# A change to a kernel

A Trainium2 kernel in raw Bass. Each change is traced through the code before it is run; then its result is given, and at the end why.

## The inputs

From the reference program:

~~~python
kernel_name = 'mk_conv_preact_d1_conv_nchw256_efd0a5'
_drawn_inputs = setup_inputs
def setup_inputs(seed: int = 0):
    np.random.seed(seed)
    _w = jnp.asarray
    def _rec_inputs():
        import jax
        import jax.numpy as jnp
        _gk = jax.random.key(seed)
        x = -0.0003957 + 1 * jax.random.normal(jax.random.fold_in(_gk, 1), (16, 256, 56, 56), jnp.float32)
        return x
    x = _rec_inputs()
    def _L0_conv_setup():
        import jax, jax.numpy as jnp
        import numpy as np
        OFFSETS8 = ((0, 1), (0, -1), (1, 0), (-1, 0), (1, 1), (1, -1), (-1, 1), (-1, -1))
        DIRS = 8
        key = jax.random.key(seed)
        k1, k2, k3, k4 = jax.random.split(key, 4)
        B, C, H, W = (16, 256, 56, 56)
        x = jax.random.normal(k1, (B, C, H, W), dtype=jnp.float32)
        dw_weight = jax.random.normal(k2, (C, 1, 3, 3), dtype=jnp.float32) * 0.1
        pw_weight = jax.random.normal(k3, (DIRS * C, C), dtype=jnp.float32) * 0.05
        pw_bias = jax.random.normal(k4, (DIRS * C,), dtype=jnp.float32) * 0.01
        return {'x': x, 'dw_weight': dw_weight, 'pw_weight': pw_weight, 'pw_bias': pw_bias}
    _L0_conv_all = _L0_conv_setup()
    _L0_conv_in = {k: v for k, v in _L0_conv_all.items() if k in ('dw_weight', 'pw_weight', 'pw_bias', )}
    del _L0_conv_all
    return {
        "x": x,
        "L0_conv_dw_weight": _L0_conv_in["dw_weight"],
        "L0_conv_pw_weight": _L0_conv_in["pw_weight"],
        "L0_conv_pw_bias": _L0_conv_in["pw_bias"],
    }
def setup_inputs(seed=0):
    import zlib
    import numpy as np
    out = dict(_drawn_inputs(seed))
    spreads = {}
    factors = {}
    for name, (base, spread) in spreads.items():
        noise = np.random.default_rng([zlib.crc32(name.encode()), seed]).standard_normal(out[name].shape)
        drawn = base * np.exp(spread * noise) if base else spread * noise
        out[name] = jnp.asarray(drawn.astype(out[name].dtype))
    for name, factor in factors.items():
        out[name] = (out[name] * factor).astype(out[name].dtype)
    return out
~~~

## The kernel

This version passes the check below. Parts that the changes do not touch are left out, as marked.

~~~python
import concourse.bass as bass
from concourse import mybir
from contextlib import ExitStack
import itertools
def preact_directional_conv(nc, x, pw_t, pw_b, dw, out):
    F32, F32R = mybir.dt.float32, mybir.dt.float32r
    ALU, ACT, AX = mybir.AluOpType, mybir.ActivationFunctionType, mybir.AxisListType
    P = 128
    B, C, H, W = x.shape
    HALVES = C // P
    DIRS = 8
    ROWS = 8
    TILES = H // ROWS
    PX = ROWS * W
    HP, WP = H + 2, W + 2
    TR = ROWS + 2
    PLANE = HP * WP
    GROUP = 8
    EPS = 1e-5
    STEPS = 2 * TILES
    BODIES = B // 2
    BANK = 512
    SLICES = 2
    SROWS = H // SLICES
    UP, DOWN, NEG = 0, 4, slice(1, 4)
    PAIRS = ((1, 5), (2, 6), (3, 7), (0, 4))
    GX_ROW = (1, 0, 2)
    NP = len(PAIRS)
    UNITS = HALVES * NP
    TAPS = 9
    CENTER = TAPS // 2
    TAPS_DVE = tuple(t for t in range(TAPS) if t != CENTER)
    NT = len(TAPS_DVE)
    CSTEPS = TILES
    SINGLE = CSTEPS - 1
    XROWS = 2 * TR
    H_SLOT = (0, 1, 2, 3, 0, 1, 2, 3, 1, 0, 2, 1, 3, 2)
    H_SLOTS = 4
    FIELD_AT = (0, 1, 2, 3, 1, 2, 3)
    FIELD_FRESH = (0, 4)
    GXR, GXW = 4 * ROWS + 2, W + 1
    GYR, GYW = 4 * ROWS + 1, W
    assert len(FIELD_AT) == TILES and len(H_SLOT) == STEPS
    UNITS_BODY = STEPS * UNITS
    MAP_GROUPS = 3
    CONV_BANK = 2 * MAP_GROUPS
    GROUPS = [q % MAP_GROUPS for q in range(UNITS_BODY - 4)] + [0, 1, 0, 2]
# ... lines 48 to 54 left out
    out_dst = out.rearrange("b (g p) h w -> b p g (h w)", p=P)
    x_all, out_all = x.rearrange("b c h w -> b c (h w)"), out.rearrange("b c h w -> b c (h w)")
    ctx = ExitStack()
    with ctx:
        def sb(name, shape, dt=F32):
            return ctx.enter_context(nc.sbuf_tensor(name, shape, dt))
        def sem(name):
            return ctx.enter_context(nc.semaphore(name))
        def window(base, dims):
            return bass.AP(base.tensor, base.offset, [list(base.ap[0])] + [list(d) for d in dims])
        xpad_t = [sb(f"xpad{i}", [P, HALVES * PLANE]) for i in range(2)]
        xpad = [t[:].rearrange("p (g r c) -> p g r c", g=HALVES, c=WP) for t in xpad_t]
        xn = [sb(f"xn{i}", [P, XROWS, WP]) for i in range(2)]
        hid = sb("hid", [P, 2, PX])
        hhi = sb("hhi", [P, H_SLOTS, 2, PX], F32R)
        hlo = sb("hlo", [P, H_SLOTS, 2, PX], F32R)
        acc = [sb(f"acc{i}", [P, HALVES, 2, 2, PX]) for i in range(2)]
        products = sb("products", [P, 5, 2, PX])
        GX_ALL = HALVES * GXR * GXW
        fields = sb("fields", [P, GX_ALL + HALVES * GYR * GYW])
        gx = fields[:, 0:GX_ALL].rearrange("p (g r c) -> p g r c", g=HALVES, c=GXW)
        gy = fields[:, GX_ALL:].rearrange("p (g r c) -> p g r c", g=HALVES, c=GYW)
        first = fields[:, 0:HALVES * H * W]
        first = first.rearrange("p (g c r w) -> p g c r w", g=HALVES, c=SLICES, w=W)
        w_raw = xpad_t[1][:, 0:HALVES * DIRS * C].rearrange("p (k m) -> p k m", k=HALVES)
        w_hi = sb("w_hi", [P, HALVES, DIRS * C], F32R)
        w_lo = sb("w_lo", [P, HALVES, DIRS * C], F32R)
        dw_f = sb("dw_f", [P, HALVES, 9])
        pb_f = sb("pb_f", [P, HALVES, DIRS])
        zeros = sb("zeros", [P, 2, WP])
        neg_half = sb("neg_half", [P, HALVES])
        spare = [sb(f"spare{i}", [P, 1]) for i in range(2)]
        squares_out = sb("squares_out", [P, SROWS, W], mybir.dt.bfloat16)
        part_sums = sb("part_sums", [P, HALVES, SLICES])
        part_neg = sb("part_neg", [P, HALVES, SLICES])
# ... lines 90 to 103 left out
        psum = ctx.enter_context(nc.psum_tensor("psum", [P, 8, BANK], F32))
        def rows_of(par, g, c):
            return xpad[par][:, g, 1 + c * SROWS:1 + (c + 1) * SROWS, 1:W + 1]
        def conv_of(n, c):
            b = 2 if isinstance(n, int) and c == 1 else CONV_BANK
            return psum[:, b:b + 2, 0:PX]
        def maps(q):
            b = 2 * GROUPS[q % UNITS_BODY]
            return psum[:, b:b + 2, 0:PX]
# ... lines 113 to 115 left out
        def step_of(c):
            ip, s = (c // CSTEPS) % 2, c % CSTEPS
            return ip, s, s % 2, 2 * (s // 2)
        def pair_of(nl):
            t = nl % TILES
            return (nl // TILES) * TPAIRS + t // 2, 2 * (t // 2), 1 if t == TILES - 1 else 2
        def left_of(j):
            return sum(1 for i in range(j % 2, j + 1, 2) if i % TPAIRS != TPAIRS - 1)
        def sums_of(nl):
            return acc[pair_of(nl)[0] % 2][:, :, :, nl % TILES % 2, :]
        def h_part(h, t, nl, kk):
            base = nl - t
            if t == TILES - 1:
                return h[:, H_SLOT[base + SINGLE], kk, :]
            return h[:, H_SLOT[base + 2 * (t // 2) + kk], t % 2, :]
        weights_in = sem("weights_in")
        small_in = sem("small_in")
        first_in = [[sem(f"first_in{g}{c}") for c in range(SLICES)] for g in range(HALVES)]
        x_in = [[sem(f"x_in{i}{g}") for g in range(HALVES)] for i in range(2)]
        laid = [sem(f"laid{i}") for i in range(2)]
        left_sent = [sem(f"left_sent{i}") for i in range(2)]
        all_sent = [sem(f"all_sent{i}") for i in range(2)]
        consts = sem("consts")
        pb_sum = sem("pb_sum")
        w_sum = sem("w_sum")
# ... lines 141 to 143 left out
        measure = sem("measure")
# ... lines 145 to 147 left out
        field_s = sem("field_s")
# ... lines 149 to 156 left out
        scaled_s = sem("scaled_s")
        prod_s = sem("prod_s")
        added_s = sem("added_s")
        sends = sem("sends")
        fold_s = sem("fold_s")
        ADDS = NP - 1
        PROD0, ADD0, SENT0 = UNITS, ADDS, 16
        TPAIRS = (TILES + 1) // 2
        HALF_STEPS = 2 * SLICES + 2
        MEASURES = HALVES * HALF_STEPS
        STAT = 10
        SCALES = 3
        CONSTS = 5
        PB_SUMS = 5
        FIRST = SLICES + 2 + 2 * (SLICES - 1)
        XN_OF = tuple(2 * HALVES - 1 if s == SINGLE else 2 if s < 2 else 1 for s in range(CSTEPS))
        START_OF = tuple(HALVES if s == SINGLE else 1 for s in range(CSTEPS))
        TAPS_OF = tuple(HALVES * NT if s == SINGLE else NT for s in range(CSTEPS))
        def upto(table, b0, c):
            return b0 * sum(table) + ((c // CSTEPS) * sum(table) + sum(table[:c % CSTEPS]))
        GELU_AT, START_AT, HHI_AT, NORM_AT = 0, 1, 2, 7
        WRAP_AT = (4, 3)
        MEASURE_AT = ((0, 3), (0, 5), (0, 6), (1, 3), (1, 4), (1, 5), (1, 6), (2, 3), (2, 4), (2, 5), (2, 6), (2, 7))
        STATS_TILE = 3
        assert len(MEASURE_AT) == MEASURES
        block = ctx.enter_context(nc.Block())
        def loop(engine, body):
            with engine.Fori(0, BODIES - 1) as i:
                body(i * STEPS, i * 2, False)
            body((BODIES - 1) * STEPS, (BODIES - 1) * 2, True)
        @block.sync
        def _(sp):
            def load_image(b, par):
                for g in range(HALVES):
                    sp.dma_start(xpad[par][:, g, 1:H + 1, 1:W + 1], x_src[b, g]).then_inc(x_in[par][g], 16)
            for g in range(HALVES):
                for c in range(SLICES):
                    sp.dma_start(first[:, g, c], x_src[0, g, :, c * SROWS:(c + 1) * SROWS, :]).then_inc(
                        first_in[g][c], 16)
            sp.dma_start(dw_f[:], dw.rearrange("(g p) t -> p g t", p=P)).then_inc(small_in, 16)
            sp.dma_start(pb_f[:], pw_b).then_inc(small_in, 16)
            sp.dma_start(w_raw, pw_t.rearrange("(k p) m -> p k m", p=P)).then_inc(weights_in, 16)
            sp.wait_ge(w_lo_s, 1)
            load_image(1, 1)
            def body(n0, b0, last):
                for nl in range(STEPS):
                    t, par = nl % TILES, (nl // TILES) % 2
                    if t == 0:
                        sp.wait_ge(field_s, n0 * 2 + (2 * nl + 4))
                        sp.dma_start(out_all[b0 + par], x_all[b0 + par]).then_inc(laid[par], 16)
                    if t == TILES - 2 and not last:
                        sp.wait_ge(field_s, n0 * 2 + (2 * nl + 4))
                        load_image(b0 + par + 2, par)
            loop(sp, body)
            for i in range(2):
                sp.wait_ge(all_sent[i], 16 * BODIES * TPAIRS + SENT0)
        @block.gpsimd
        def _(pool):
            nc.gpsimd.memset(neg_half[:], -0.5).then_inc(consts, 1)
            nc.gpsimd.memset(zeros[:], 0.0).then_inc(consts, 1)
            nc.gpsimd.memset(moments[:], 0.0).then_inc(consts, 1)
            for i in range(2):
                nc.gpsimd.memset(xn[i][:], 0.0).then_inc(consts, 1)
            pool.sem_inc(added_s, ADD0)
            pool.wait_ge(consts, CONSTS)
            for i in range(2):
                pool.dma_start(spare[i][:], zeros[:, 0, 0:1]).then_inc(all_sent[i], SENT0)
            for c in range(SLICES):
                pool.wait_ge(first_in[0][c], 16)
                nc.gpsimd.tensor_copy(rows_of(0, 0, c), first[:, 0, c]).then_inc(x_in[0][0], 16 // SLICES)
            def norm_scales(j, par):
                pool.wait_ge(stat, j * STAT + STAT)
                nc.gpsimd.tensor_tensor(rstd[par][:], var_eps[:], neg_half[:], ALU.pow).then_inc(scales, 1)
                pool.wait_ge(scales, j * SCALES + 1)
                nc.gpsimd.tensor_tensor(shift[par][:], mean_b[:, 0:3:2], rstd[par][:], ALU.mult).then_inc(scales, 1)
                nc.gpsimd.tensor_tensor(bias[par][:], pb_f[:], window(rstd[par][:], [[1, HALVES], [0, DIRS]]),
                                        ALU.mult).then_inc(scales, 1)
            def split_h(n, c):
                pool.wait_ge(hhi_s, n + (c + 1))
                slot = H_SLOT[c % STEPS]
                nc.gpsimd.tensor_tensor(hlo[:, slot], hid[:], hhi[:, slot].bitcast(F32),
                                        ALU.subtract).then_inc(hlo_s, 1)
            def differences(b0, nl):
                t, ip = nl % TILES, (nl // TILES) % 2
                if t == 0:
                    pool.wait_ge(wraps, b0 * 4 + (nl // TILES) * 4 + 4)
                lo = 0 if t in FIELD_FRESH else 1
                v, r, f = xpad[ip], t * ROWS, FIELD_AT[t] * ROWS
                nc.gpsimd.tensor_tensor(gx[:, :, f + 2 * lo:f + TR, :], v[:, :, r + 2 * lo:r + TR, 1:WP],
                                        v[:, :, r + 2 * lo:r + TR, 0:WP - 1], ALU.subtract).then_inc(field_s, 1)
                nc.gpsimd.tensor_tensor(gy[:, :, f + lo:f + ROWS + 1, :], v[:, :, r + lo + 1:r + TR, 1:W + 1],
                                        v[:, :, r + lo:r + ROWS + 1, 1:W + 1], ALU.subtract).then_inc(field_s, 1)
            def add_pair(n0, nl, k):
                pool.wait_ge(prod_s, n0 * UNITS + (nl * UNITS + (k + 1) * HALVES + PROD0))
                if k > 1:
                    pool.wait_ge(added_s, n0 * ADDS + (nl * ADDS + k - 1 + ADD0))
                if k == 1:
                    a, p = sums_of(nl)[:, 1], products[:, 0]
                else:
                    a = sums_of(nl).rearrange("p g s x -> p (g s) x")
                    p = products[:, 2 * k - 3:2 * k - 1].rearrange("p g s x -> p (g s) x")
                nc.gpsimd.tensor_tensor(a, a, p, ALU.add).then_inc(added_s, 1)
            def send(b0, nl, sign, done):
                j, t, width = pair_of(nl)
                pool.sem_inc(sends, 1)
                a = acc[j % 2][:, :, sign, 0:width, :].rearrange("p g t x -> p g (t x)")
                pool.dma_start(out_dst[b0 + nl // TILES, :, :, t * PX:(t + width) * PX], a,
                               accum_op=ALU.add).then_inc(done, 16)
            def send_left(n0, b0, nl):
                j, t, width = pair_of(nl)
                if t == 0:
                    pool.wait_ge(laid[nl // TILES], b0 * 8 + 16)
                pool.wait_ge(added_s, n0 * ADDS + ((nl + 1) * ADDS + ADD0))
                send(b0, nl, 0, left_sent[j % 2])
            def send_right(b0, nl):
                j = pair_of(nl)[0]
                pool.wait_ge(left_sent[j % 2], b0 * (8 * left_of(2 * TPAIRS - 2 + j % 2)) + 16 * left_of(j))
                send(b0, nl, 1, all_sent[j % 2])
            def send_single(n0, b0, nl):
                pool.wait_ge(added_s, n0 * ADDS + ((nl + 1) * ADDS + ADD0))
                a = sums_of(nl)
                nc.gpsimd.tensor_tensor(a[:, :, 1], a[:, :, 1], a[:, :, 0], ALU.add).then_inc(fold_s, 1)
                pool.wait_ge(fold_s, b0 + (nl // TILES + 1))
                send(b0, nl, 1, all_sent[pair_of(nl)[0] % 2])
            pool.wait_ge(pb_sum, PB_SUMS)
            norm_scales(0, 0)
            pool.wait_ge(w_hi_s, 1)
            nc.gpsimd.tensor_tensor(w_lo[:], w_raw, w_hi[:].bitcast(F32), ALU.subtract).then_inc(w_lo_s, 1)
            pool.wait_ge(first_s, FIRST)
            pool.wait_ge(x_in[0][1], 16)
            pool.wait_ge(measure, MEASURES)
            differences(0, 0)
            split_h(0, 0)
            split_h(0, 1)
            def body(n0, b0, last):
                for nl in range(STEPS):
                    t, par = nl % TILES, nl // TILES
                    more = lambda k: not (last and nl + k >= STEPS)
                    if more(1):
                        differences(b0, nl + 1)
                    if more(2):
                        split_h(n0, nl + 2)
                    add_pair(n0, nl, 1)
                    if t == STATS_TILE and not (last and par):
                        norm_scales(b0 + par + 1, 1 - par)
                    if t and t % 2 == 0:
                        send_right(b0, nl - 1)
                    add_pair(n0, nl, 2)
                    add_pair(n0, nl, 3)
                    if t == TILES - 1:
                        send_single(n0, b0, nl)
                    elif t % 2:
                        send_left(n0, b0, nl)
            loop(pool, body)
        @block.scalar
        def _(act):
            def wrap(b, par):
                for g in range(HALVES):
                    act.wait_ge(x_in[par][g], (b - par) * 8 + 16)
                v = xpad[par]
                nc.scalar.copy(v[:, :, 1:H + 1, 0:1], v[:, :, 1:H + 1, W:W + 1]).then_inc(wraps, 1)
                nc.scalar.copy(v[:, :, 1:H + 1, W + 1:WP], v[:, :, 1:H + 1, 1:2]).then_inc(wraps, 1)
                act.wait_ge(wraps, b * 4 + 2)
                nc.scalar.copy(v[:, :, 0:1, :], v[:, :, H:H + 1, :]).then_inc(wraps, 1)
                nc.scalar.copy(v[:, :, H + 1:HP, :], v[:, :, 1:2, :]).then_inc(wraps, 1)
# ... lines 322 to 327 left out
            def slice_squares(rows, g, c):
                nc.scalar.activation(squares_out[:], rows, ACT.Square, bias=moments[:, 2 * g:2 * g + 1],
                                     accum_out=part_sq[:, g, c:c + 1]).then_inc(measure, 1)
            def variance(g):
                nc.scalar.activation(part_var[:, g, :], part_sq[:, g, :], ACT.Copy, scale=1.0 / (H * W),
                                     accum_out=moments[:, 2 * g + 1:2 * g + 2]).then_inc(measure, 1)
# ... lines 334 to 349 left out
            def measure_first():
# ... lines 351 to 361 left out
                        slice_squares(first[:, 0, i - SLICES - 1], 0, i - SLICES - 1)
                    else:
                        variance(0)
                for c in range(SLICES):
                    act.wait_ge(first_in[1][c], 16)
                    nc.scalar.copy(rows_of(0, 1, c), first[:, 1, c]).then_inc(x_in[0][1], 16 // SLICES)
                act.wait_ge(first_s, SLICES + 2)
                act.wait_ge(measure, HALF_STEPS)
                slice_squares(first[:, 1, SLICES - 1], 1, SLICES - 1)
                act.wait_ge(first_s, FIRST)
                act.wait_ge(measure, HALF_STEPS + 1)
                variance(1)
                act.sem_inc(measure, MEASURES - HALF_STEPS - 2)
# ... lines 375 to 438 left out
            def body(n0, b0, last):
                for nl in range(STEPS):
                    t, par = nl % TILES, nl // TILES
                    more = lambda k: not (last and nl + k >= STEPS)
                    for u in range(UNITS):
                        add_bias(n0, nl, u)
                        if (t, u) in MEASURE_AT and not (last and par):
                            measure_step(b0 + par + 1, 1 - par, MEASURE_AT.index((t, u)))
                        if u == GELU_AT and more(2):
                            gelu(n0, b0, nl + 2)
                        if u == START_AT and more(3):
                            start_conv(n0, b0, nl + 3)
                        if u == HHI_AT and more(2):
                            split_h_hi(n0, nl + 2)
                        if u == NORM_AT and more(4):
                            normalise(b0, nl + 4)
                        if (t, u) == WRAP_AT and not (last and par):
                            wrap(b0 + par + 1, 1 - par)
            loop(act, body)
        @block.vector
        def _(dve):
            def group_stats(b):
                done = [0]
                def then(ins):
                    ins.then_inc(stat, 1)
                    done[0] += 1
                def wait():
                    dve.wait_ge(stat, b * STAT + done[0])
                by8 = lambda v: v.rearrange("p (a e) -> p a e", e=GROUP)
                wide = lambda v: window(v, [[1, 32 // GROUP], [0, GROUP]])
                dve.wait_ge(measure, b * MEASURES + MEASURES)
                then(nc.vector.transpose(mom_t[:], moments[:]))
                yield
                wait()
                then(nc.vector.reduce_sum(sums[:], by8(mom_t[:]), axis=AX.X))
                yield
                wait()
                then(nc.vector.tensor_scalar(by8(mean_t[:]), wide(sums[:]), 1.0 / GROUP, None, ALU.mult))
                yield
                wait()
                then(nc.vector.tensor_tensor(dev_t[:], mom_t[:], mean_t[:], ALU.subtract))
                yield
                wait()
                then(nc.vector.tensor_tensor(dev_t[:], dev_t[:], dev_t[:], ALU.mult))
                yield
                wait()
                then(nc.vector.reduce_sum(sums[:], by8(dev_t[:]), axis=AX.X))
                yield
                wait()
                then(nc.vector.tensor_scalar(by8(devs_t[:]), wide(sums[:]), 1.0 / GROUP, None, ALU.mult))
                yield
                wait()
                then(nc.vector.transpose(mean_b[:], mean_t[:]))
                yield
                then(nc.vector.transpose(devs_b[:], devs_t[:]))
                yield
                wait()
                then(nc.vector.scalar_tensor_tensor(var_eps[:], mean_b[:, 1:4:2], EPS, devs_b[:, 0:3:2],
                                                    ALU.add, ALU.add))
                yield
            def product(n0, nl, u, to):
                t, q = nl % TILES, nl * UNITS + u
                k, g = divmod(u, HALVES)
                r = FIELD_AT[t] * ROWS
                if u == 0:
                    dve.wait_ge(field_s, n0 * 2 + (2 * nl + 2))
                if k < len(GX_ROW):
                    at = (g * GXR + r + GX_ROW[k]) * GXW
                    field = window(fields[:, at:at + 1], [[1, 2], [GXW, ROWS], [1, W]])
                else:
                    at = GX_ALL + (g * GYR + r) * GYW
                    field = window(fields[:, at:at + 1], [[GYW, 2], [GYW, ROWS], [1, W]])
                dve.wait_ge(biased_s, n0 * (2 * UNITS) + (2 * q + 2))
                return nc.vector.tensor_tensor(to.rearrange("p s (r c) -> p s r c", c=W),
                                               maps(q).rearrange("p s (r c) -> p s r c", c=W), field, ALU.mult)
            def first_product(n0, b0, nl, g):
                j, t, width = pair_of(nl)
                if g == 0 and nl % TILES == t:
                    dve.wait_ge(all_sent[j % 2], b0 * (8 * TPAIRS) + (16 * (j // 2) + SENT0))
                product(n0, nl, g, sums_of(nl)[:, g]).then_inc(prod_s, 1)
            def second_product(n0, nl):
                product(n0, nl, HALVES, maps(nl * UNITS + HALVES)).then_inc(scaled_s, 1)
            def second_add(n0, nl):
                u = HALVES
                dve.wait_ge(prod_s, n0 * UNITS + (nl * UNITS + 1 + PROD0))
                dve.wait_ge(scaled_s, n0 + (nl + 1))
                a = sums_of(nl)[:, 0]
                nc.vector.tensor_tensor(a, maps(nl * UNITS + u), a, ALU.add).then_inc(prod_s, 1)
            def kept_product(n0, nl, u):
                k, g = divmod(u, HALVES)
                if g == 0 or k == 1:
                    dve.wait_ge(added_s, n0 * ADDS + (nl * ADDS + k - ADDS + ADD0))
                product(n0, nl, u, products[:, 2 * k - 3 + g if k > 1 else 0]).then_inc(prod_s, 1)
            def tap(n0, b0, c, j):
                ip, s, g, t = step_of(c)
                conv = conv_of(n0, c)
                ky, kx = divmod(TAPS_DVE[j], 3)
                if s == SINGLE:
                    for g in range(HALVES):
                        if j == 0:
                            dve.wait_ge(start_s, upto(START_OF, b0, c) + (g + 1))
                        else:
                            dve.wait_ge(tap_s, upto(TAPS_OF, b0, c) + (2 * (j - 1) + g + 1))
                        d = conv[:, g, :].rearrange("p (r c) -> p r c", c=W)
                        nc.vector.scalar_tensor_tensor(
                            d, xn[c % 2][:, g * TR + ky:g * TR + ky + ROWS, kx:kx + W],
                            dw_f[:, g, TAPS_DVE[j]:TAPS_DVE[j] + 1], d, ALU.mult, ALU.add).then_inc(tap_s, 1)
                    return
                if j == 0:
                    dve.wait_ge(start_s, upto(START_OF, b0, c + 1))
                else:
                    dve.wait_ge(tap_s, upto(TAPS_OF, b0, c) + j)
                d = conv.rearrange("p a (r c) -> p a r c", c=W)
                nc.vector.scalar_tensor_tensor(
                    d, xn[c % 2][:, ky:ky + 2 * ROWS, kx:kx + W].rearrange("p (a r) c -> p a r c", a=2),
                    dw_f[:, g, TAPS_DVE[j]:TAPS_DVE[j] + 1], d, ALU.mult, ALU.add).then_inc(tap_s, 1)
            def measure_first():
                dve.wait_ge(consts, CONSTS)
                centered = acc[0][:].rearrange("p g s t x -> p (g s t x)")[:, 0:SROWS * W]
                for c in range(SLICES):
                    dve.wait_ge(first_in[1][c], 16)
                    nc.vector.reduce_sum(part_sums[:, 1, c:c + 1], first[:, 1, c].rearrange("p r w -> p (r w)"),
                                         axis=AX.X).then_inc(first_s, 1)
                dve.wait_ge(first_s, SLICES)
                nc.vector.reduce_sum(sums[:, 0:1], part_sums[:, 1, :], axis=AX.X).then_inc(first_s, 1)
                dve.wait_ge(first_s, SLICES + 1)
                nc.vector.tensor_scalar(moments[:, 2:3], sums[:, 0:1], -1.0 / (H * W), None,
                                        ALU.mult).then_inc(first_s, 1)
                for c in range(SLICES - 1):
                    dve.wait_ge(first_s, SLICES + 2 + 2 * c)
                    nc.vector.tensor_scalar(centered, first[:, 1, c].rearrange("p r w -> p (r w)"),
                                            moments[:, 2:3], None, ALU.add).then_inc(first_s, 1)
                    dve.wait_ge(first_s, SLICES + 3 + 2 * c)
                    nc.vector.scalar_tensor_tensor(centered, centered, 1.0, centered, ALU.mult, ALU.mult,
                                                   accum_out=part_sq[:, 1, c:c + 1]).then_inc(first_s, 1)
# ... lines 574 to 591 left out
            join(w_raw, C, w_sum)
            dve.wait_ge(w_sum, PB_SUMS)
            nc.vector.tensor_copy(w_hi[:], w_raw).then_inc(w_hi_s, 1)
            dve.sem_inc(prod_s, PROD0)
            for c in range(3):
                for j in range(NT):
                    tap(0, 0, c, j)
            def body(n0, b0, last):
                for nl in range(STEPS):
                    t, par = nl % TILES, nl // TILES
                    taps = iter(range(NT) if not (last and nl + 3 >= STEPS) else ())
                    def tap_next():
                        for j in itertools.islice(taps, 1):
                            tap(n0, b0, nl + 3, j)
                    stats = iter(group_stats(b0 + par + 1) if t == STATS_TILE and not (last and par) else ())
                    def stats_next():
                        for _step in itertools.islice(stats, 1):
                            pass
                    first_product(n0, b0, nl, 0)
                    stats_next()
                    first_product(n0, b0, nl, 1)
                    stats_next()
                    tap_next()
                    stats_next()
                    second_product(n0, nl)
                    stats_next()
                    tap_next()
                    stats_next()
                    second_add(n0, nl)
                    stats_next()
                    kept_product(n0, nl, 3)
                    stats_next()
                    tap_next()
                    stats_next()
                    kept_product(n0, nl, 4)
                    stats_next()
                    tap_next()
                    stats_next()
                    kept_product(n0, nl, 5)
                    tap_next()
                    kept_product(n0, nl, 6)
                    tap_next()
                    tap_next()
                    kept_product(n0, nl, 7)
                    tap_next()
            loop(dve, body)
        @block.tensor
        def _(pe):
            def make_maps(n0, nl, u):
                t, q = nl % TILES, nl * UNITS + u
                need = nl + (1 if t == TILES - 1 else 2)
                wanted = t % 2 == 0
                pe.wait_ge(prod_s, n0 * UNITS + (last_user(q) + 1 + PROD0))
                if u == 0 and wanted:
                    pe.wait_ge(hhi_s, n0 + need)
                for side in range(2):
                    d, g = unit_map(u, side)
                    col = d * C + g * P
                    steps = [(w, hhi, kk) for kk in range(HALVES) for w in (w_hi, w_lo)]
                    steps += [(w_hi, hlo, kk) for kk in range(HALVES)]
                    for s, (w, h, kk) in enumerate(steps):
                        if u == 0 and side == 0 and s == 2 * HALVES and wanted:
                            pe.wait_ge(hlo_s, n0 + need)
                        last = nc.tensor.matmul(maps(q)[:, side, :], w[:, kk, col:col + P], h_part(h, t, nl, kk),
                                                start=s == 0, stop=s == len(steps) - 1)
                    last.then_inc(maps_s, 1)
            pe.wait_ge(w_lo_s, 1)
            def body(n0, b0, last):
                for nl in range(STEPS):
                    for u in range(UNITS):
                        make_maps(n0, nl, u)
            loop(pe, body)
def kernel(x, L0_conv_dw_weight, L0_conv_pw_weight, L0_conv_pw_bias):
    import numpy as np
    import concourse.bacc as bacc
# ... lines 667 to 679 left out
    args = {k: nc.dram_tensor(k, a.shape, mybir.dt.from_np(a.dtype), kind="ExternalInput").ap()
            for k, a in arrays.items()}
    out = nc.dram_tensor("out", x.shape, mybir.dt.float32, kind="ExternalOutput").ap()
# ... lines 683 to 686 left out
~~~

## The check

Each version is built for the chip and then run in the instruction-level simulator with its race detector on. The run must end, and the outputs must be finite and agree with the reference within bounds. A version can fail by a data race, a semaphore race, a deadlock, NaN or inf, wrong values, a read of memory that it has not written, or a refusal by the build. The simulator fills memory that was never written with NaN and refuses most reads of bytes that still belong to an earlier tile. The race detector takes semaphore waits and drains, with what follows from them, as order. Queue order serves between TensorE's matmuls and transposes, except in the row-tile case below; on another engine it does not order a compute instruction's write after an earlier compute instruction's read, whatever the distance. It also counts as data races, when nothing orders them, two engines on one PSUM bank and 32-partition quadrant, reads included; two matmuls from different row tiles of one tiling mode into one bank and quadrant; and two Pool instructions in which different Q7 cores both read or both write the same 16 partitions, the cores being counted from each operand's start partition. A wait on an engine's compute instruction covers its earlier compute instructions. Most reads of SBUF or PSUM bytes last written under another tensor's name are refused, padding included.

## Change 1, to the kernel above

~~~diff
--- before.py
+++ after.py
@@ -36,11 +36,11 @@
     XROWS = 2 * TR
     H_SLOT = (0, 1, 2, 3, 0, 1, 2, 3, 1, 0, 2, 1, 3, 2)
     H_SLOTS = 4
-    FIELD_AT = (0, 1, 2, 3, 1, 2, 3)
-    FIELD_FRESH = (0, 4)
-    GXR, GXW = 4 * ROWS + 2, W + 1
-    GYR, GYW = 4 * ROWS + 1, W
-    assert len(FIELD_AT) == TILES and len(H_SLOT) == STEPS
+    FIELD_AT = (0, 1, 2, 0, 1, 2, 0, 2, 0, 1, 2, 0, 1, 2)
+    FIELD_FRESH = (0, 3, 6, 7, 8, 11)
+    GXR, GXW = 3 * ROWS + 2, W + 1
+    GYR, GYW = 3 * ROWS + 1, W
+    assert len(FIELD_AT) == STEPS == len(H_SLOT)
     UNITS_BODY = STEPS * UNITS
     MAP_GROUPS = 3
     CONV_BANK = 2 * MAP_GROUPS
@@ -68,13 +68,17 @@
         hid = sb("hid", [P, 2, PX])
         hhi = sb("hhi", [P, H_SLOTS, 2, PX], F32R)
         hlo = sb("hlo", [P, H_SLOTS, 2, PX], F32R)
-        acc = [sb(f"acc{i}", [P, HALVES, 2, 2, PX]) for i in range(2)]
+        PAIR_SUMS = HALVES * 2 * 2 * PX
+        sums_t = sb("acc", [P, 2 * PAIR_SUMS + PAIR_SUMS // 2])
+        acc = [sums_t[:, i * PAIR_SUMS:(i + 1) * PAIR_SUMS].rearrange("p (g s t x) -> p g s t x", g=HALVES, s=2, t=2)
+               for i in range(2)]
+        acc.append(sums_t[:, 2 * PAIR_SUMS:].rearrange("p (g s t x) -> p g s t x", g=HALVES, s=2, t=1))
         products = sb("products", [P, 5, 2, PX])
         GX_ALL = HALVES * GXR * GXW
         fields = sb("fields", [P, GX_ALL + HALVES * GYR * GYW])
         gx = fields[:, 0:GX_ALL].rearrange("p (g r c) -> p g r c", g=HALVES, c=GXW)
         gy = fields[:, GX_ALL:].rearrange("p (g r c) -> p g r c", g=HALVES, c=GYW)
-        first = fields[:, 0:HALVES * H * W]
+        first = sums_t[:, 0:HALVES * H * W]
         first = first.rearrange("p (g c r w) -> p g c r w", g=HALVES, c=SLICES, w=W)
         w_raw = xpad_t[1][:, 0:HALVES * DIRS * C].rearrange("p (k m) -> p k m", k=HALVES)
         w_hi = sb("w_hi", [P, HALVES, DIRS * C], F32R)
@@ -83,7 +87,6 @@
         pb_f = sb("pb_f", [P, HALVES, DIRS])
         zeros = sb("zeros", [P, 2, WP])
         neg_half = sb("neg_half", [P, HALVES])
-        spare = [sb(f"spare{i}", [P, 1]) for i in range(2)]
         squares_out = sb("squares_out", [P, SROWS, W], mybir.dt.bfloat16)
         part_sums = sb("part_sums", [P, HALVES, SLICES])
         part_neg = sb("part_neg", [P, HALVES, SLICES])
@@ -116,13 +119,14 @@
         def step_of(c):
             ip, s = (c // CSTEPS) % 2, c % CSTEPS
             return ip, s, s % 2, 2 * (s // 2)
-        def pair_of(nl):
-            t = nl % TILES
-            return (nl // TILES) * TPAIRS + t // 2, 2 * (t // 2), 1 if t == TILES - 1 else 2
-        def left_of(j):
-            return sum(1 for i in range(j % 2, j + 1, 2) if i % TPAIRS != TPAIRS - 1)
-        def sums_of(nl):
-            return acc[pair_of(nl)[0] % 2][:, :, :, nl % TILES % 2, :]
+        def place_of(n):
+            b, t = divmod(n, TILES)
+            if t == TILES - 1:
+                return b, 2, b, t, 1
+            k = b * TPAIRS + t // 2
+            return b, k % 2, k // 2, t - t % 2, 2
+        def sums_of(n):
+            return acc[place_of(n)[1]][:, :, :, n % TILES - place_of(n)[3], :]
         def h_part(h, t, nl, kk):
             base = nl - t
             if t == TILES - 1:
@@ -134,7 +138,7 @@
         x_in = [[sem(f"x_in{i}{g}") for g in range(HALVES)] for i in range(2)]
         laid = [sem(f"laid{i}") for i in range(2)]
         left_sent = [sem(f"left_sent{i}") for i in range(2)]
-        all_sent = [sem(f"all_sent{i}") for i in range(2)]
+        all_sent = [sem(f"all_sent{i}") for i in range(3)]
         consts = sem("consts")
         pb_sum = sem("pb_sum")
         w_sum = sem("w_sum")
@@ -159,9 +163,12 @@
         added_s = sem("added_s")
         sends = sem("sends")
         fold_s = sem("fold_s")
+        last_x = sem("last_x")
+        final_s = sem("final_s")
+        last_sent = [sem(f"last_sent{g}") for g in range(HALVES)]
         ADDS = NP - 1
-        PROD0, ADD0, SENT0 = UNITS, ADDS, 16
-        TPAIRS = (TILES + 1) // 2
+        PROD0, ADD0 = UNITS, ADDS
+        TPAIRS = TILES // 2
         HALF_STEPS = 2 * SLICES + 2
         MEASURES = HALVES * HALF_STEPS
         STAT = 10
@@ -176,14 +183,13 @@
             return b0 * sum(table) + ((c // CSTEPS) * sum(table) + sum(table[:c % CSTEPS]))
         GELU_AT, START_AT, HHI_AT, NORM_AT = 0, 1, 2, 7
         WRAP_AT = (4, 3)
-        MEASURE_AT = ((0, 3), (0, 5), (0, 6), (1, 3), (1, 4), (1, 5), (1, 6), (2, 3), (2, 4), (2, 5), (2, 6), (2, 7))
-        STATS_TILE = 3
+        MEASURE_AT = ((0, 3), (0, 4), (0, 5), (0, 6), (1, 3), (1, 4), (1, 5), (1, 6), (2, 2), (2, 3), (2, 4), (2, 5))
+        STATS_TILE, SCALES_TILE = 2, 3
         assert len(MEASURE_AT) == MEASURES
         block = ctx.enter_context(nc.Block())
-        def loop(engine, body):
-            with engine.Fori(0, BODIES - 1) as i:
-                body(i * STEPS, i * 2, False)
-            body((BODIES - 1) * STEPS, (BODIES - 1) * 2, True)
+        def run(body):
+            for i in range(BODIES):
+                body(i * STEPS, i * 2, i == BODIES - 1)
         @block.sync
         def _(sp):
             def load_image(b, par):
@@ -207,9 +213,17 @@
                     if t == TILES - 2 and not last:
                         sp.wait_ge(field_s, n0 * 2 + (2 * nl + 4))
                         load_image(b0 + par + 2, par)
-            loop(sp, body)
+            run(body)
+            sp.wait_ge(laid[1], 16 * BODIES)
+            for g in range(HALVES):
+                sp.wait_ge(final_s, g + 1)
+                sp.dma_start(out_dst[B - 1, :, g, (TILES - 1) * PX:TILES * PX],
+                             products[:, g, 0, :]).then_inc(last_sent[g], 16)
+            for g in range(HALVES):
+                sp.wait_ge(last_sent[g], 16)
             for i in range(2):
-                sp.wait_ge(all_sent[i], 16 * BODIES * TPAIRS + SENT0)
+                sp.wait_ge(all_sent[i], 16 * (B * TPAIRS // 2))
+            sp.wait_ge(all_sent[2], 16 * (B - 1))
         @block.gpsimd
         def _(pool):
             nc.gpsimd.memset(neg_half[:], -0.5).then_inc(consts, 1)
@@ -219,11 +233,10 @@
                 nc.gpsimd.memset(xn[i][:], 0.0).then_inc(consts, 1)
             pool.sem_inc(added_s, ADD0)
             pool.wait_ge(consts, CONSTS)
-            for i in range(2):
-                pool.dma_start(spare[i][:], zeros[:, 0, 0:1]).then_inc(all_sent[i], SENT0)
-            for c in range(SLICES):
-                pool.wait_ge(first_in[0][c], 16)
-                nc.gpsimd.tensor_copy(rows_of(0, 0, c), first[:, 0, c]).then_inc(x_in[0][0], 16 // SLICES)
+            for g in range(HALVES):
+                for c in range(SLICES):
+                    pool.wait_ge(first_in[g][c], 16)
+                    nc.gpsimd.tensor_copy(rows_of(0, g, c), first[:, g, c]).then_inc(x_in[0][g], 16 // SLICES)
             def norm_scales(j, par):
                 pool.wait_ge(stat, j * STAT + STAT)
                 nc.gpsimd.tensor_tensor(rstd[par][:], var_eps[:], neg_half[:], ALU.pow).then_inc(scales, 1)
@@ -236,78 +249,89 @@
                 slot = H_SLOT[c % STEPS]
                 nc.gpsimd.tensor_tensor(hlo[:, slot], hid[:], hhi[:, slot].bitcast(F32),
                                         ALU.subtract).then_inc(hlo_s, 1)
-            def differences(b0, nl):
+            def differences(b0, nl, axis):
                 t, ip = nl % TILES, (nl // TILES) % 2
-                if t == 0:
+                if t == 0 and axis == 0:
                     pool.wait_ge(wraps, b0 * 4 + (nl // TILES) * 4 + 4)
-                lo = 0 if t in FIELD_FRESH else 1
-                v, r, f = xpad[ip], t * ROWS, FIELD_AT[t] * ROWS
-                nc.gpsimd.tensor_tensor(gx[:, :, f + 2 * lo:f + TR, :], v[:, :, r + 2 * lo:r + TR, 1:WP],
-                                        v[:, :, r + 2 * lo:r + TR, 0:WP - 1], ALU.subtract).then_inc(field_s, 1)
-                nc.gpsimd.tensor_tensor(gy[:, :, f + lo:f + ROWS + 1, :], v[:, :, r + lo + 1:r + TR, 1:W + 1],
-                                        v[:, :, r + lo:r + ROWS + 1, 1:W + 1], ALU.subtract).then_inc(field_s, 1)
+                lo = 0 if nl % STEPS in FIELD_FRESH else 1
+                v, r, f = xpad[ip], t * ROWS, FIELD_AT[nl % STEPS] * ROWS
+                if axis == 0:
+                    nc.gpsimd.tensor_tensor(gx[:, :, f + 2 * lo:f + TR, :], v[:, :, r + 2 * lo:r + TR, 1:WP],
+                                            v[:, :, r + 2 * lo:r + TR, 0:WP - 1],
+                                            ALU.subtract).then_inc(field_s, 1)
+                else:
+                    nc.gpsimd.tensor_tensor(gy[:, :, f + lo:f + ROWS + 1, :], v[:, :, r + lo + 1:r + TR, 1:W + 1],
+                                            v[:, :, r + lo:r + ROWS + 1, 1:W + 1],
+                                            ALU.subtract).then_inc(field_s, 1)
             def add_pair(n0, nl, k):
                 pool.wait_ge(prod_s, n0 * UNITS + (nl * UNITS + (k + 1) * HALVES + PROD0))
                 if k > 1:
                     pool.wait_ge(added_s, n0 * ADDS + (nl * ADDS + k - 1 + ADD0))
                 if k == 1:
-                    a, p = sums_of(nl)[:, 1], products[:, 0]
+                    a, p = sums_of(n0 + nl)[:, 1], products[:, 0]
                 else:
-                    a = sums_of(nl).rearrange("p g s x -> p (g s) x")
+                    a = sums_of(n0 + nl).rearrange("p g s x -> p (g s) x")
                     p = products[:, 2 * k - 3:2 * k - 1].rearrange("p g s x -> p (g s) x")
                 nc.gpsimd.tensor_tensor(a, a, p, ALU.add).then_inc(added_s, 1)
-            def send(b0, nl, sign, done):
-                j, t, width = pair_of(nl)
+            def send(n, sign, done):
+                b, buf, used, t, width = place_of(n)
                 pool.sem_inc(sends, 1)
-                a = acc[j % 2][:, :, sign, 0:width, :].rearrange("p g t x -> p g (t x)")
-                pool.dma_start(out_dst[b0 + nl // TILES, :, :, t * PX:(t + width) * PX], a,
-                               accum_op=ALU.add).then_inc(done, 16)
-            def send_left(n0, b0, nl):
-                j, t, width = pair_of(nl)
-                if t == 0:
-                    pool.wait_ge(laid[nl // TILES], b0 * 8 + 16)
-                pool.wait_ge(added_s, n0 * ADDS + ((nl + 1) * ADDS + ADD0))
-                send(b0, nl, 0, left_sent[j % 2])
-            def send_right(b0, nl):
-                j = pair_of(nl)[0]
-                pool.wait_ge(left_sent[j % 2], b0 * (8 * left_of(2 * TPAIRS - 2 + j % 2)) + 16 * left_of(j))
-                send(b0, nl, 1, all_sent[j % 2])
-            def send_single(n0, b0, nl):
-                pool.wait_ge(added_s, n0 * ADDS + ((nl + 1) * ADDS + ADD0))
-                a = sums_of(nl)
+                pool.dma_start(out_dst[b, :, :, t * PX:(t + width) * PX],
+                               acc[buf][:, :, sign].rearrange("p g t x -> p g (t x)"),
+                               accum_op=ALU.add).then_inc(done[buf], 16)
+            def send_left(n):
+                if n % TILES == 1:
+                    pool.wait_ge(laid[n // TILES % 2], 16 * (n // TILES // 2 + 1))
+                pool.wait_ge(added_s, (n + 1) * ADDS + ADD0)
+                send(n, 0, left_sent)
+            def send_right(n):
+                b, buf, used, t, width = place_of(n)
+                pool.wait_ge(left_sent[buf], 16 * (used + 1))
+                send(n, 1, all_sent)
+            def fold(n):
+                pool.wait_ge(added_s, (n + 1) * ADDS + ADD0)
+                a = sums_of(n)
                 nc.gpsimd.tensor_tensor(a[:, :, 1], a[:, :, 1], a[:, :, 0], ALU.add).then_inc(fold_s, 1)
-                pool.wait_ge(fold_s, b0 + (nl // TILES + 1))
-                send(b0, nl, 1, all_sent[pair_of(nl)[0] % 2])
+            def send_folded(n):
+                pool.wait_ge(fold_s, n // TILES + 1)
+                send(n, 1, all_sent)
             pool.wait_ge(pb_sum, PB_SUMS)
             norm_scales(0, 0)
             pool.wait_ge(w_hi_s, 1)
             nc.gpsimd.tensor_tensor(w_lo[:], w_raw, w_hi[:].bitcast(F32), ALU.subtract).then_inc(w_lo_s, 1)
             pool.wait_ge(first_s, FIRST)
-            pool.wait_ge(x_in[0][1], 16)
-            pool.wait_ge(measure, MEASURES)
-            differences(0, 0)
+            for axis in range(2):
+                differences(0, 0, axis)
             split_h(0, 0)
             split_h(0, 1)
             def body(n0, b0, last):
                 for nl in range(STEPS):
                     t, par = nl % TILES, nl // TILES
                     more = lambda k: not (last and nl + k >= STEPS)
+                    n = n0 + nl
                     if more(1):
-                        differences(b0, nl + 1)
+                        differences(b0, nl + 1, 0)
+                    if t == 0 and n:
+                        send_folded(n - 1)
+                    elif t and t % 2 == 0:
+                        send_left(n - 1)
+                    if more(1):
+                        differences(b0, nl + 1, 1)
                     if more(2):
                         split_h(n0, nl + 2)
-                    add_pair(n0, nl, 1)
-                    if t == STATS_TILE and not (last and par):
+                    if more(1):
+                        add_pair(n0, nl, 1)
+                    if t == SCALES_TILE and not (last and par):
                         norm_scales(b0 + par + 1, 1 - par)
+                    if more(1):
+                        add_pair(n0, nl, 2)
                     if t and t % 2 == 0:
-                        send_right(b0, nl - 1)
-                    add_pair(n0, nl, 2)
-                    add_pair(n0, nl, 3)
-                    if t == TILES - 1:
-                        send_single(n0, b0, nl)
-                    elif t % 2:
-                        send_left(n0, b0, nl)
-            loop(pool, body)
+                        send_right(n - 1)
+                    if more(1):
+                        add_pair(n0, nl, 3)
+                        if t == TILES - 1:
+                            fold(n)
+            run(body)
         @block.scalar
         def _(act):
             def wrap(b, par):
@@ -362,9 +386,6 @@
                         slice_squares(first[:, 0, i - SLICES - 1], 0, i - SLICES - 1)
                     else:
                         variance(0)
-                for c in range(SLICES):
-                    act.wait_ge(first_in[1][c], 16)
-                    nc.scalar.copy(rows_of(0, 1, c), first[:, 1, c]).then_inc(x_in[0][1], 16 // SLICES)
                 act.wait_ge(first_s, SLICES + 2)
                 act.wait_ge(measure, HALF_STEPS)
                 slice_squares(first[:, 1, SLICES - 1], 1, SLICES - 1)
@@ -454,7 +475,7 @@
                             normalise(b0, nl + 4)
                         if (t, u) == WRAP_AT and not (last and par):
                             wrap(b0 + par + 1, 1 - par)
-            loop(act, body)
+            run(body)
         @block.vector
         def _(dve):
             def group_stats(b):
@@ -499,7 +520,7 @@
             def product(n0, nl, u, to):
                 t, q = nl % TILES, nl * UNITS + u
                 k, g = divmod(u, HALVES)
-                r = FIELD_AT[t] * ROWS
+                r = FIELD_AT[nl] * ROWS
                 if u == 0:
                     dve.wait_ge(field_s, n0 * 2 + (2 * nl + 2))
                 if k < len(GX_ROW):
@@ -511,24 +532,46 @@
                 dve.wait_ge(biased_s, n0 * (2 * UNITS) + (2 * q + 2))
                 return nc.vector.tensor_tensor(to.rearrange("p s (r c) -> p s r c", c=W),
                                                maps(q).rearrange("p s (r c) -> p s r c", c=W), field, ALU.mult)
-            def first_product(n0, b0, nl, g):
-                j, t, width = pair_of(nl)
-                if g == 0 and nl % TILES == t:
-                    dve.wait_ge(all_sent[j % 2], b0 * (8 * TPAIRS) + (16 * (j // 2) + SENT0))
-                product(n0, nl, g, sums_of(nl)[:, g]).then_inc(prod_s, 1)
+            def first_product(n0, nl, g):
+                b, buf, used, t, width = place_of(n0 + nl)
+                if g == 0 and nl % TILES == t and used:
+                    dve.wait_ge(all_sent[buf], 16 * used)
+                product(n0, nl, g, sums_of(n0 + nl)[:, g]).then_inc(prod_s, 1)
             def second_product(n0, nl):
                 product(n0, nl, HALVES, maps(nl * UNITS + HALVES)).then_inc(scaled_s, 1)
             def second_add(n0, nl):
                 u = HALVES
                 dve.wait_ge(prod_s, n0 * UNITS + (nl * UNITS + 1 + PROD0))
                 dve.wait_ge(scaled_s, n0 + (nl + 1))
-                a = sums_of(nl)[:, 0]
+                a = sums_of(n0 + nl)[:, 0]
                 nc.vector.tensor_tensor(a, maps(nl * UNITS + u), a, ALU.add).then_inc(prod_s, 1)
             def kept_product(n0, nl, u):
                 k, g = divmod(u, HALVES)
                 if g == 0 or k == 1:
                     dve.wait_ge(added_s, n0 * ADDS + (nl * ADDS + k - ADDS + ADD0))
                 product(n0, nl, u, products[:, 2 * k - 3 + g if k > 1 else 0]).then_inc(prod_s, 1)
+            def last_tile(n0, nl):
+                n, par = n0 + nl, (nl // TILES) % 2
+                a, r = sums_of(n), 1 + (TILES - 1) * ROWS
+                first_product(n0, nl, 0)
+                first_product(n0, nl, 1)
+                dve.wait_ge(added_s, n * ADDS + ADD0)
+                for u in range(HALVES, UNITS):
+                    g = u % HALVES
+                    product(n0, nl, u, maps(nl * UNITS + u)).then_inc(scaled_s, 1)
+                    if u == HALVES:
+                        dve.wait_ge(prod_s, n * UNITS + HALVES + PROD0)
+                        right = a[:, :, 1].rearrange("p g (r c) -> p g r c", c=W)
+                        nc.vector.tensor_tensor(right, right, xpad[par][:, :, r:r + ROWS, 1:W + 1],
+                                                ALU.add).then_inc(last_x, 1)
+                        dve.wait_ge(last_x, 1)
+                    dve.wait_ge(prod_s, n * UNITS + (u - HALVES) + 1 + PROD0)
+                    dve.wait_ge(scaled_s, n + (u - HALVES) + 1)
+                    nc.vector.tensor_tensor(a[:, g], maps(nl * UNITS + u), a[:, g], ALU.add).then_inc(prod_s, 1)
+                    if u >= UNITS - HALVES:
+                        dve.wait_ge(prod_s, n * UNITS + u + 1 + PROD0)
+                        nc.vector.tensor_tensor(products[:, g, 0, :], a[:, g, 0], a[:, g, 1],
+                                                ALU.add).then_inc(final_s, 1)
             def tap(n0, b0, c, j):
                 ip, s, g, t = step_of(c)
                 conv = conv_of(n0, c)
@@ -554,7 +597,7 @@
                     dw_f[:, g, TAPS_DVE[j]:TAPS_DVE[j] + 1], d, ALU.mult, ALU.add).then_inc(tap_s, 1)
             def measure_first():
                 dve.wait_ge(consts, CONSTS)
-                centered = acc[0][:].rearrange("p g s t x -> p (g s t x)")[:, 0:SROWS * W]
+                centered = fields[:, 0:SROWS * W]
                 for c in range(SLICES):
                     dve.wait_ge(first_in[1][c], 16)
                     nc.vector.reduce_sum(part_sums[:, 1, c:c + 1], first[:, 1, c].rearrange("p r w -> p (r w)"),
@@ -596,27 +639,28 @@
             for c in range(3):
                 for j in range(NT):
                     tap(0, 0, c, j)
+            stats = iter(())
+            def stats_next():
+                for _step in itertools.islice(stats, 1):
+                    pass
             def body(n0, b0, last):
+                nonlocal stats
                 for nl in range(STEPS):
                     t, par = nl % TILES, nl // TILES
                     taps = iter(range(NT) if not (last and nl + 3 >= STEPS) else ())
                     def tap_next():
                         for j in itertools.islice(taps, 1):
                             tap(n0, b0, nl + 3, j)
-                    stats = iter(group_stats(b0 + par + 1) if t == STATS_TILE and not (last and par) else ())
-                    def stats_next():
-                        for _step in itertools.islice(stats, 1):
-                            pass
-                    first_product(n0, b0, nl, 0)
-                    stats_next()
-                    first_product(n0, b0, nl, 1)
+                    if last and nl == STEPS - 1:
+                        last_tile(n0, nl)
+                        return
+                    first_product(n0, nl, 0)
+                    stats_next()
+                    first_product(n0, nl, 1)
                     stats_next()
                     tap_next()
-                    stats_next()
                     second_product(n0, nl)
-                    stats_next()
                     tap_next()
-                    stats_next()
                     second_add(n0, nl)
                     stats_next()
                     kept_product(n0, nl, 3)
@@ -624,17 +668,22 @@
                     tap_next()
                     stats_next()
                     kept_product(n0, nl, 4)
-                    stats_next()
                     tap_next()
-                    stats_next()
                     kept_product(n0, nl, 5)
                     tap_next()
                     kept_product(n0, nl, 6)
+                    if t == STATS_TILE and not (last and par):
+                        stats = iter(group_stats(b0 + par + 1))
+                    stats_next()
                     tap_next()
+                    stats_next()
                     tap_next()
+                    stats_next()
                     kept_product(n0, nl, 7)
                     tap_next()
-            loop(dve, body)
+                    stats_next()
+                    stats_next()
+            run(body)
         @block.tensor
         def _(pe):
             def make_maps(n0, nl, u):
@@ -660,7 +709,7 @@
                 for nl in range(STEPS):
                     for u in range(UNITS):
                         make_maps(n0, nl, u)
-            loop(pe, body)
+            run(body)
 def kernel(x, L0_conv_dw_weight, L0_conv_pw_weight, L0_conv_pw_bias):
     import numpy as np
     import concourse.bacc as bacc
~~~

### Trace

1. Hunks in order.
- FIELD_AT becomes a 14-entry table and FIELD_FRESH has six entries. gx has 26 rows and gy 25.
- acc becomes one tensor `sums_t` with three views. `first` moves from fields to `sums_t`, and `spare` goes.
- `place_of` replaces `pair_of`/`left_of`. TPAIRS is 3. all_sent gets a third semaphore; last_x, final_s and last_sent are new.
- MEASURE_AT, STATS_TILE=2 and SCALES_TILE=3 change. `loop` with Fori becomes the unrolled `run`.
- SP: final stores and new end waits. Pool: both halves of `first` copied, differences split by axis, sends moved, fold apart from its send.
- ACT: its copies to xpad removed. DVE: `last_tile`, `centered` in fields, stats spread over two tiles.

2. Constants: B=16, TILES=7, STEPS=14, BODIES=8, UNITS=8, ADDS=3, PX=448. Global n runs 0..111. Space: sums 7168 to 8960 floats, fields 7572 to 5764, spare −2, so a net shrink of 18 floats.

3. Does a differences write hit rows still being read? Pool writes tile n+1 at iteration n, after `add_pair(n-1,3)` waited for all products of n-1. Only tile n may be reading.
- Slots are 0,1,2,0,1,2,0,2,0,1,2,0,1,2. gx slots cover rows 0-9, 8-17, 16-25.
- Fresh index 3 writes 0-9 while index 2 reads 16-25. Index 4 writes 10-17 while index 3 reads 0-9. Index 6 writes 0-9 against 16-25, and index 7 writes 16-25 against 0-9.
- Index 8 is fresh at 0-9 against index 7 at 16-25. Index 11 is fresh after slot 2, and index 14 wraps to fresh slot 0 after index 13 in slot 2.
- Each non-fresh index follows the slot just below, so its two kept gx rows hold the right image rows. gy keeps one row (f), written as the predecessor's row f+8. Disjoint and correct.

4. Does `centered` in fields race with differences(0,0)? DVE's first_s increments number 2+1+1+1+1=6=FIRST, and `pool.wait_ge(first_s, FIRST)` stays before differences. The extent of 1568 floats fits 5764. The removed measure wait protected ACT reads of `first` in fields, which no longer lies there.

5. Who orders the first sums writes (n=0) after readers of `first`? Floats 0..6271 span acc[0] and acc[1].
- Pool copies: `dve.wait_ge(field_s, 2)` covers earlier Pool instructions.
- ACT squares: `dve.wait_ge(biased_s, 2)` covers earlier ACT work. add_bias is left out, but it is called from ACT's body.
- DVE's own reads end in first_s increments that its own waits meet: SLICES for the reduces, 5 for the centring.
- The loads are reached through first_in waits. All accesses use one tensor name.

6. Removed ACT waits on first_in[1]: ACT still reads `first[:, 1, 1]` in slice_squares. `act.wait_ge(first_s, SLICES + 2)` follows DVE increments made after DVE waited on first_in[1][0] and [1][1]. Covered. For xpad half 1, Pool gives x_in[0][1] 8+8=16, and `wrap` waits on 16 for both g. Differences wait on wraps ≥4, which follows. The prologue's calls are left out; normalise needs the image in xpad.

7. place_of and the send counts.
- n=1: b=0, k=0, buf 0, used 0, t=0. n=3: buf 1. n=5: k=2, buf 0, used 1. n=6: buf 2, used 0. n=8: k=3, buf 1, used 1.
- DVE at n=4 waits all_sent[0] ≥16; that right send is issued at Pool iteration 2. n=7 waits all_sent[1] ≥16, issued at iteration 4. n=13 waits all_sent[2] ≥16, issued at iteration 7. No cycle.
- The wait on all_sent also covers the left DMA, since `send_right` waits on left_sent[buf] 16*(used+1) first.
- Ends: 48 pairs over two buffers give 24 each, matching `B * TPAIRS // 2`; folded sends number 15, matching B-1.
- The next DMA on each of these semaphores is issued only after DVE passed the wait on the last one, so increments do not mix.

8. The two accumulates and the laid copy on one region: send_left at n%7==1 waits laid[b%2] ≥16*(b//2+1); right follows left; the folded region is separate and later. The Trainium skill requires that an accumulating DMA wait for the earlier DMA's semaphore, and these waits do so.

9. The fold: `fold` waits added_s ≥(n+1)*3+3, so tile 6 is complete; `send_folded` waits fold_s ≥b+1. The next writer of acc[2] waits on all_sent[2]. At n=111 add_pair and fold are skipped, while send_left(110) and send_right(110) still run; 110 has its adds, 333+3=336.

10. last_tile at n=111.
- After its first products it waits added_s ≥336, so every Pool read of products is over before their reuse.
- prod_s: first products give n*8+1, n*8+2 (plus 8), and the add for u gives n*8+u+1. The add for u waits n*8+u-1, the add on the same g two units before. For u=2 the x add is closed by last_x, itself after both first products. For u=3 the same last_x holds.
- scaled_s: 111 before, then one per u; the wait n+u-1 is exact.
- Rows 49..56 of xpad[1] are the last tile of image 15, not overwritten since no load follows. The load is reached through x_in, ACT and biased_s.
- Each instruction has at most one PSUM input and fp32 output, all at partition 0.
- PE sees prod_s counted per map only after the in-place product and its add, so maps groups 0,1,0,2 are freed properly. last_user is left out but its counts keep their meaning.
- SP waits laid[1] ≥128, then final_s 1 and 2, and stores products over the copied x. Since x was added into the right sums, the value is x+left+right. Correct.

11. Stats: ten instructions. Tile 2 calls stats_next five times after unit 6; tile 3 calls it after units 0 and 1, after second_add, after unit 3 and after the following tap: ten before kept_product 4. Pool's norm_scales in tile 3 waits stat after add_pair 1, which needs only unit 3. Is there a circle through measure? DVE's wait comes after product (2,6), and ACT does MEASURE (2,5) before add_bias (2,6). No circle. ACT's normalise at (3,7) gets its scales as before.

12. Unrolling: conv_of picks bank 2 for an int n and c==1. Body calls use c ≥2, so CONV_BANK is kept. H_SLOT and GROUPS are indexed modulo the body. `nonlocal stats` binds the engine-level name, so a generator survives into tile 3.

13. SP's waits: field_s at t==0 and t==5 needs 2(n+2), reached by both axes of tile n+1; between the axes Pool waits only on fold, left adds or laid. laid for image b is issued at t==0 after differences of tile 1, and send_left waits for it at iteration 2, after those differences. No circle.

14. No fault was found. The riskiest new access is the overwrite of `first` by the sums at n=0, closed by `dve.wait_ge(biased_s, ...)` and the field_s wait; next is the products reuse, closed by `dve.wait_ge(added_s, n * ADDS + ADD0)`. What remains open is the left-out text, such as join. The forecast is a pass.

Verdict before the run: it passes the check (chance of passing: 84 in 100).

### Result

The version passed the check. It also gave the right result on a Trainium2 chip.

## Why change 1 passed

A near version failed with a data race:

~~~text
RaceCondition: Single-core race (core 0)
WRITE(products) without proper synchronization with prior op READ(products) which is Pool instruction #854, but this WRITE is only synchronized with Pool instructions through #853.
Prior Instruction I-1965 :  PL TensorTensor wait:S[prod_s]>=892 out=[dt.float32@acc_set+5824:[[8960, 128], [896, 2], [1, 448]]] in=[dt.float32@acc_set+5824:[[8960, 128], [896, 2], [1, 448]], dt.float32@products_set:[[4480, 128], [1, 896]]] op=AluOpType.add  update:S[added_s]++1
[cut]
~~~

From that version to this one:

~~~diff
--- before.py
+++ after.py
@@ -556,4 +556,5 @@
                 first_product(n0, nl, 0)
                 first_product(n0, nl, 1)
+                dve.wait_ge(added_s, n * ADDS + ADD0)
                 for u in range(HALVES, UNITS):
                     g = u % HALVES
~~~

The easiest place to break is the reuse of `products` in `last_tile`. The final sums go to `products[:, g, 0, :]`, while Pool's `add_pair` for tile 110 still reads that buffer. In ordinary tiles the waits in `kept_product` cover the reuse. `last_tile` never calls it.

The near version lacked only `dve.wait_ge(added_s, n * ADDS + ADD0)`. The read in its message waits for `prod_s>=892`. That is 110*8+4+8, the k == 1 add of tile 110. Its offset 5824 is 3584+1792+448, the odd tile's sums of the second channel half (g = 1) in `acc[1]`; the step of 896 with count 2 takes its left and right sums. The message orders the write only through Pool #853. That is likely the y difference for tile 111, the Pool instruction just before that add and covered by the `field_s` wait.

With the line, DVE waits for 111*3+3 = 336. Three adds for each of tiles 0 to 110 plus ADD0 give exactly 336, so all reads of `products[:, 0]` and `products[:, 1]` are complete. At the end Pool skips its adds for tile 111, so no later one reads the buffer. The deciding rule comes from the check's text and the message: a write on one engine after a read on another needs a semaphore wait that covers the read.

The trace in hindsight. The forecast was right. Step 10 decided it: `added_s` at 336 puts every Pool read of `products` before the reuse, and the near version's race shows that this wait is needed. The pass settles for the checker the doubts over `join`, `add_bias` and `last_user`. Steps 5, 6 and 10 leaned on those or other left-out lines and said so for `add_bias` and `last_user`. Step 14 ranked the overwrite of `first` above the `products` reuse.

To carry over. When a special last iteration bypasses the helper that normally writes a shared buffer, list the waits inside that helper. Check that the new path waits for the other engine's last reads of the previous iteration before it reuses the buffer.
